# A change to a kernel

A Trainium2 kernel in raw Bass. Each change is traced through the code before it is run; then its result is given, and at the end why.

## The inputs

The reference program's inputs, by name, type and shape:

~~~text
x: float32 [6250, 256]
src: int32 [200000]
dst: int32 [200000]
L0_gnn_W1: float32 [256, 256]
L0_gnn_att_src1: float32 [4, 64]
L0_gnn_att_dst1: float32 [4, 64]
L0_gnn_b1: float32 [256]
L0_gnn_W2: float32 [256, 256]
L0_gnn_att_src2: float32 [1, 256]
L0_gnn_att_dst2: float32 [1, 256]
L0_gnn_b2: float32 [256]
L0_ffn_gate_w: float32 [256, 8]
L0_ffn_gate_b: float32 [8]
L0_ffn_W1: float32 [8, 256, 512]
L0_ffn_b1: float32 [8, 512]
L0_ffn_W2: float32 [8, 512, 256]
L0_ffn_b2: float32 [8, 256]
~~~

## The kernel

This version passes the check below. Parts that the changes do not touch are left out, as marked.

~~~python
import concourse.bass as bass
from concourse import mybir
from contextlib import ExitStack
F32 = mybir.dt.float32
I32 = mybir.dt.int32
BF16 = mybir.dt.bfloat16
U32 = mybir.dt.uint32
ALU = mybir.AluOpType
ACT = mybir.ActivationFunctionType
AX = mybir.AxisListType
RMAX = bass.bass_isa.ReduceOp.max
P = 128
N = 6250
E = 200000
D = 256
HEADS = 4
HID = 512
EXPERTS = 8
NT = -(-N // P)
LAST = N - (NT - 1) * P
# ... lines 21 to 24 left out
ST = 8
SPLIT = 14
SETS = 4
PAIRS = (WINDOWS + NT - 1 + NT) // 2
STEPS = -(-2 * PAIRS // (SETS * ST)) * SETS
ITEMS = STEPS * ST
# ... lines 31 to 36 left out
SLOT_TILES = (2 * N + EXPERTS * (P - 1)) // P
SLOT_TILES += SLOT_TILES % 2
SLOTS = SLOT_TILES * P
CLEAR = -(-SLOTS // STEPS)
AHEAD = 2
class Done:
    def __init__(self, eng, sem, base=0):
        self.eng, self.sem, self.base, self.n = eng, sem, base, 0
    def then_wait(self, instruction, carrier=None, before=0):
        self.n += 1
        instruction.then_inc(self.sem, 1)
        self.eng.wait_ge(self.sem, self.base + self.n)
        if carrier is not None:
# ... lines 50 to 52 left out
        self.eng, self.ops, self.cell, self.sem = eng, vector_or_gpsimd, cell, sem
# ... lines 54 to 62 left out
        for way in range(ways):
# ... lines 64 to 66 left out
def number(step):
    return isinstance(step, int)
def early(step):
    return number(step) and step < 2
def build(nc, x, src, dst, w1, a_src1, a_dst1, b1, w2, a_src2, a_dst2, b2,
          gate_w, gate_b, fw1, fb1, fw2, fb2, out):
    with ExitStack() as ctx:
# ... lines 74 to 79 left out
        keep.minus_node = k("minus_node", [P, 1], F32)
# ... lines 81 to 84 left out
        keep.home = k("home", [P, NT], F32)
        keep.spare = k("spare_home", [P, SLOT_TILES], F32)
        keep.bank = [ctx.enter_context(nc.psum_tensor(f"bank{n}", [P, 512], F32)) for n in range(8)]
        keep.acc = k("acc", [P, NT + 1, D + HEADS], F32)
# ... lines 89 to 92 left out
        keep.loc_row = dram("loc_row", [BLOCKS * P, W], BF16)
        keep.tile_row = dram("tile_row", [BLOCKS, P], I32)
        keep.table = [dram("table1", [NT * P, D + HEADS], F32), dram("table2", [NT * P, D + 1], F32)]
        keep.x_padded = dram("x_padded", [NT * P, D], F32)
        keep.mid = dram("mid_x", [NT * P, D], F32)
        keep.sent = dram("sent", [STEPS * CLEAR, D + 1], F32)
        keep.back = dram("back", [(2 * NT + SLOT_TILES) * P, D], F32)
        keep.expert_row = dram("expert_row", [1, P], I32)
        with ExitStack() as edge_ctx:
            eb = keep.within(edge_ctx)
            eb.src_idx = eb.sb("src_idx", [P, ITEMS, G], I32)
            eb.dst_loc = eb.sb("dst_loc", [P, ITEMS, G], F32)
            eb.tile_of = eb.sb("tile_of", [1, BLOCKS * P], I32)
            eb.sd = eb.sb("sd", [P, NT, 2 * HEADS], F32)
            eb.du = eb.sb("du", [P, NT + 1, 2 * HEADS], F32)
            eb.du3 = eb.sb("du3", [P, NT + 1, 3, 2 * HEADS], BF16)
            eb.wx = eb.sb("wx", [P, 2, D + 2 * HEADS], F32)
# ... lines 110 to 115 stand in the diff
            shift_phase(nc, keep, eb, 1, HEADS)
            edge_phase(nc, keep, eb, 1, HEADS, b1=b1, x=x)
            shift_phase(nc, keep, eb, 2, 1)
            edge_phase(nc, keep, eb, 2, 1, b2=b2, gate_w=gate_w, clear=keep.sent)
        keep.clear_semaphores()
        with ExitStack() as ffn_ctx:
            fb = keep.within(ffn_ctx)
# ... lines 123 to 129 left out
            fb.table_of = fb.sb("expert_and_row_of", [1, 2 * SLOT_TILES], I32)
# ... lines 131 to 133 left out
class Buffers:
    def __init__(self, nc, ctx, sems=None):
        self.nc, self.ctx = nc, ctx
        self.sems = [] if sems is None else sems
    def within(self, ctx):
        return Buffers(self.nc, ctx, self.sems)
    def sb(self, name, shape, dt):
        return self.ctx.enter_context(self.nc.sbuf_tensor(name, shape, dt))
    def sem(self, name):
        self.sems.append(self.nc.alloc_semaphore(name=name))
        return self.sems[-1]
    def clear_semaphores(self):
        self.nc.clear_and_free_semaphores(list(self.sems))
        self.nc.all_engine_barrier()
        self.sems.clear()
def start_phase(nc, kp, eb, x, src, dst, weights):
    main = E // W
    rest = E - main * W
    rows = WROWS // SPLIT
    R = D + HEADS
    C = D + 2 * HEADS
    SETS = 4
    TURN_2, COPY_2, FOLD_2, KEEP_2 = 1, 2, 3, 4
# ... lines 157 to 162 stand in the diff
        firstf = b.sb("firstf", [rows, SPLIT], F32)
        pad_src = b.sb("pad_src", [1, WROWS * W - E], I32)
        pad_dst = b.sb("pad_dst", [1, WROWS * W - E], I32)
        low = b.sb("low", [P, NT + 1], F32)
        item = b.sb("item", [P, BLOCKS], F32)
        below = b.sb("below", [rows, NT + 1, SPLIT], F32)
        count = b.sb("count", [rows, NT + 1], F32)
# ... lines 170 to 197 left out
        xt = b.sb("xt", [P, XSETS + 1, D], F32)
# ... lines 199 to 235 left out
        xt_zeroed = b.sem("xt_zeroed")
# ... lines 237 to 251 left out
        place = lambda t: XSETS if t == NT - 1 else t % XSETS
        with nc.Block() as block:
            @block.gpsimd
            def _(pool):
                done = Done(pool, pool_done)
                done.then_wait(nc.gpsimd.memset(kp.ident[:, :], 0.0))
                nc.gpsimd.affine_select(out=kp.ident[:, :], in_=kp.ident[:, :], compare_op=ALU.not_equal, fill=1.0,
                                        base=0, pattern=[[-1, P]], channel_multiplier=1).then_inc(const_done, 1)
                nc.gpsimd.iota(kp.col[:, :], [[1, P]], base=0, channel_multiplier=0,
                               allow_small_or_imprecise_dtypes=True).then_inc(const_done, 1)
                nc.gpsimd.iota(kp.minus_node[:, :], [[0, 1]], base=0, channel_multiplier=-1,
                               allow_small_or_imprecise_dtypes=True).then_inc(const_done, 1)
                nc.gpsimd.iota(low[:, :], [[P, NT + 1]], base=0, channel_multiplier=0,
                               allow_small_or_imprecise_dtypes=True).then_inc(const_done, 1)
                nc.gpsimd.iota(item[:, :], [[P, BLOCKS]], base=0, channel_multiplier=1,
                               allow_small_or_imprecise_dtypes=True).then_inc(const_done, 1)
                nc.gpsimd.iota(low_key[:, 0:NT], [[P, NT]], base=0, channel_multiplier=0,
                               allow_small_or_imprecise_dtypes=True).then_inc(const_done, 1)
                nc.gpsimd.iota(low_key[:, NT:NT + 1], [[0, 1]], base=0, channel_multiplier=P,
                               allow_small_or_imprecise_dtypes=True).then_inc(const_done, 1)
                nc.gpsimd.iota(place_of[:, 0:1], [[0, 1]], base=-NT * P, channel_multiplier=P,
                               allow_small_or_imprecise_dtypes=True).then_inc(const_done, 1)
                nc.gpsimd.iota(tile_id[:, :], [[0, 1]], base=0, channel_multiplier=1,
                               allow_small_or_imprecise_dtypes=True).then_inc(const_done, 1)
                nc.gpsimd.iota(item_row[:, :], [[1, BLOCKS * P]], base=0, channel_multiplier=0,
                               allow_small_or_imprecise_dtypes=True).then_inc(const_done, 1)
                nc.gpsimd.iota(kp.node[:, :], [[0, 1]], base=0, channel_multiplier=1,
                               allow_small_or_imprecise_dtypes=True).then_inc(const_done, 1)
                nc.gpsimd.iota(kp.node_rows[:, :], [[0, 1]], base=0, channel_multiplier=P,
# ... lines 281 to 287 stand in the diff
                done.then_wait(nc.gpsimd.memset(kp.lower[:, :], 1.0))
                nc.gpsimd.affine_select(out=kp.lower[:, :], in_=kp.lower[:, :], compare_op=ALU.is_gt, fill=0.0,
                                        base=0, pattern=[[1, P]], channel_multiplier=-1).then_inc(const_done, 1)
                def gather(blk):
                    if blk >= 2:
                        pool.wait_ge(val_ready, 2 * (blk - 1))
                    for n, table in enumerate((kp.src_win, kp.dst_win)):
                        pool.indirect_dma_start(raw[:, blk % 2, n, :], None, table,
                                                bass.IndirectOffsetOnAxis(win_i[:, blk:blk + 1], 0)).then_inc(
                                                    raw_in[blk % 2], 16)
                def store(t):
                    pool.wait_ge(kept, t + 1)
                    pool.dma_start(kp.table[0][t * P:(t + 1) * P, :], kp.acc[:, t, 0:R]).then_inc(table_out, 16)
                for t in range(NT):
# ... lines 302 to 305 left out
                    if t in BLOCK_AT and BLOCK_AT.index(t) + 2 < BLOCKS:
                        gather(BLOCK_AT.index(t) + 2)
# ... lines 308 to 310 left out
            def _(sp):
                def load(t):
                    if t % 2 == 1:
                        return
                    if t >= XSETS:
                        sp.wait_ge(y_ready, min(t - XSETS + 2, NT))
                    pair = t // 2 % (XSETS // 2)
                    if t == NT - 1:
                        sp.dma_start(xt[0:LAST, XSETS, :], x[t * P:N, :]).then_inc(x_in[pair], 16)
                    else:
                        sp.dma_start(xt[:, place(t):place(t) + 2, :],
                                     x[t * P:(t + 2) * P, :].rearrange("(a p) d -> p a d", p=P)).then_inc(x_in[pair], 16)
                sp.wait_ge(xt_zeroed, 1)
                for t in range(SETS):
                    load(t)
# ... lines 326 to 333 left out
                for t in range(SETS, XSETS):
                    load(t)
# ... lines 336 to 342 left out
                for t in range(XSETS, NT):
                    load(t)
# ... lines 345 to 347 left out
                    if t - 9 in BLOCK_AT:
                        blk = BLOCK_AT.index(t - 9)
                        sp.wait_ge(loc_ready, blk + 1)
                        sp.dma_start(kp.loc_row[blk * P:(blk + 1) * P, :], loc16[:, blk % 2, :]
                                     ).then_inc(loc_written[blk % 2], 16)
                for blk in range(BLOCKS):
                    if BLOCK_AT[blk] + 9 >= NT:
                        sp.wait_ge(loc_ready, blk + 1)
                        sp.dma_start(kp.loc_row[blk * P:(blk + 1) * P, :], loc16[:, blk % 2, :]
# ... lines 357 to 364 left out
            def _(dve):
# ... lines 366 to 368 left out
                def begin_norm(t):
                    way = t % SETS
                    dve.wait_ge(x_in[t // 2 % (XSETS // 2)], (t // XSETS + 1) * 16)
                    first_done.then_wait(nc.vector.bn_stats(st[:, way, :], xt[:, place(t), :]))
                    nc.vector.bn_aggr(mv[:, way, :], st[:, way, :]).then_inc(var_ready, 1)
                def end_norm(t):
# ... lines 375 to 380 left out
                    ts(y[:, way, :], xt[:, place(t), :], mv[:, way, 0:1], rs[:, way:way + 1], ALU.subtract, ALU.mult
# ... lines 382 to 386 left out
                def widen_att():
# ... lines 388 to 391 left out
                    nc.vector.tensor_tensor(wide_vec[:, :].rearrange("r (h f) -> r h f", h=HEADS),
                                            vec[0][:, :].unsqueeze(1).to_broadcast([2 * HEADS, HEADS, D // HEADS]),
                                            own[:, :].unsqueeze(2).to_broadcast([2 * HEADS, HEADS, D // HEADS]),
# ... lines 395 to 406 left out
                def count_windows():
# ... lines 408 to 410 left out
                    done.then_wait(tt(below[:, :, :], firstf[:, :].unsqueeze(1).to_broadcast([rows, NT + 1, SPLIT]),
                                      low[0:rows, :].unsqueeze(2).to_broadcast([rows, NT + 1, SPLIT]), ALU.is_lt))
# ... lines 413 to 453 left out
                nc.vector.memset(xt[:, XSETS, :], 0.0).then_inc(xt_zeroed, 1)
# ... lines 455 to 459 left out
                nc.vector.memset(kp.acc[:, NT, :], 0.0)
# ... lines 461 to 471 left out
                for t in range(NT):
# ... lines 473 to 487 left out
                    if t in BLOCK_AT:
                        plan_block(BLOCK_AT.index(t))
            @block.tensor
            def _(pe):
# ... lines 492 to 568 left out
                for t in range(NT):
# ... lines 570 to 585 left out
                    if t in BLOCK_AT:
                        turn_block(BLOCK_AT.index(t))
            @block.scalar
            def _(act):
                def root(t):
                    act.wait_ge(var_ready, t + 1)
                    nc.scalar.activation(rs[:, t % SETS:t % SETS + 1], mv[:, t % SETS, 1:2], ACT.Sqrt, bias=eps[:, 0:1]
# ... lines 593 to 598 left out
                def keep(t):
                    act.wait_ge(product, t + 1)
                    nc.scalar.copy(kp.acc[:, t, 0:R], prod[t % 2][:, 0:R]).then_inc(kept, 1)
                    nc.scalar.copy(eb.sd[:, t, :], prod[t % 2][:, D:C]).then_inc(sd_kept, 1)
                def keep_block(blk):
                    act.wait_ge(plan_turned, blk + 1)
                    few = min(P, ITEMS - blk * P)
                    for n, dest in enumerate((eb.src_idx, eb.dst_loc)):
                        nc.scalar.copy(dest[:, blk * P:blk * P + few, 0],
                                       kp.bank[4 + 2 * (blk % 2) + n][:, 0:few]).then_inc(plan_stored, 1)
                for n, (w, a_src, a_dst) in enumerate(weights):
                    H = heads_of[n]
                    for c_ in range(2):
                        act.dma_start(wx[n][:, c_, 0:D], w[c_ * P:(c_ + 1) * P, :]).then_inc(w_in[n], 16)
# ... lines 613 to 618 stand in the diff
                root(2)
                copy_turned(1)
                for t in range(NT):
                    if t + 3 < NT:
                        root(t + 3)
# ... lines 624 to 629 stand in the diff
                    if t in BLOCK_AT:
                        keep_block(BLOCK_AT.index(t))
                act.wait_ge(plan_stored, 2 * BLOCKS)
                act.wait_ge(kept, NT)
                act.wait_ge(sd_kept, NT)
def shift_phase(nc, kp, eb, layer, heads):
    H = heads
    R = D + H
    with ExitStack() as ctx:
# ... lines 639 to 669 left out
        with nc.Block() as block:
            @block.gpsimd
            def _(pool):
                for s in range(AHEAD):
                    for n in range(ST):
                        pool.indirect_dma_start(eb.rows[:, s, n, 0:R], None, kp.table[layer - 1],
                                                bass.IndirectOffsetOnAxis(eb.src_idx[:, s * ST + n, 0:1], 0)
# ... lines 677 to 680 left out
                with pool.If(is_wide > 0):
                    met.after_waits(0)
                    with pool.Fori(0, ITEMS) as i:
                        pool.wait_ge(idx_ready, i + 1)
                        met.after_waits(i + 1)
                        for g in range(G):
                            pool.indirect_dma_start(row[:, g, :], None, kp.table[layer - 1],
                                                    bass.IndirectOffsetOnAxis(idx[:, g:g + 1], 0)).then_inc(row_in, 16)
# ... lines 689 to 716 left out
            def _(dve):
# ... lines 718 to 721 left out
                nc.vector.tensor_tensor(ends[0:LAST, 0:H], ends[0:LAST, 0:H], eb.sd[0:LAST, NT - 1, 0:H], ALU.max)
                done.then_wait(nc.vector.tensor_tensor(ends[0:LAST, H:2 * H], ends[0:LAST, H:2 * H],
                                                       eb.sd[0:LAST, NT - 1, 0:H], ALU.min))
# ... lines 725 to 736 left out
                done.then_wait(nc.vector.tensor_copy(
                    eb.seg[:, 0:NT, 0:H], all_ends[:, 0:H].unsqueeze(1).to_broadcast([P, NT, H])))
                dve.wait_ge(wide_ready, 1)
                is_wide = dve.value_load(wide[0:1, 0:1], min_val=0, max_val=1)
                with dve.If(is_wide > 0):
# ... lines 742 to 745 left out
                    with dve.Fori(0, ITEMS) as i:
                        slow.base, slow.n = i * (1 + 2 * G), 0
                        t = dve.value_load(eb.tile_of[0:1, bass.ds(i, 1)], min_val=0, max_val=NT)
                        slow.then_wait(nc.vector.tensor_tensor(
                            pen[:, :, :], kp.col[:, :].unsqueeze(1).to_broadcast([P, G, P]),
                            eb.dst_loc[:, i, :].unsqueeze(2).to_broadcast([P, G, P]), ALU.is_equal))
# ... lines 752 to 789 left out
                nc.vector.tensor_copy(kp.acc[:, 0:NT, D:D + H], ws[:, :, 0:H])
                own = kp.acc[:, 0:NT, 0:D].rearrange("p t (h f) -> p t h f", h=H)
                done.then_wait(nc.vector.tensor_tensor(
                    own, own, ws[:, :, 0:H].unsqueeze(3).to_broadcast([P, NT, H, D // H]), ALU.mult))
def edge_phase(nc, kp, eb, layer, heads, b1=None, x=None, b2=None, gate_w=None, clear=None):
    H = heads
    R = D + H
    table = kp.table[layer - 1]
    PIECES = 2
    PIECE = ST // PIECES
    PAIR = 2
# ... lines 801 to 807 stand in the diff
        idx = b.sb(f"idx_{layer}", [P, SETS, ST], I32)
# ... lines 809 to 815 stand in the diff
        rows_in = eb.rows_in[layer - 1]
        hit_ready = b.sem(f"hit_ready_{layer}")
        loc_in = [b.sem(f"loc_in{j}_{layer}") for j in range(2)]
        gap_ready = b.sem(f"gap_ready_{layer}")
        hit_t_ready = b.sem(f"hit_t_ready_{layer}")
        spread = b.sem(f"du_spread_{layer}")
        arg_done = b.sem(f"arg_dve_done_{layer}")
# ... lines 823 to 828 left out
        weight = kp.bank[0][:, 0:ST * H].rearrange("p (n h) -> p n h", n=ST)
        col = kp.bank[1][:, 0:P]
        du_edge = kp.bank[1][:, P:P + ST * 2 * H].rearrange("p (n c) -> p n c", n=ST)
# ... lines 832 to 844 left out
        yt = b.sb(f"tile_yt_{layer}", [P, D], F32)
        if first_layer:
            share = kp.bank[1][:, 448:448 + HEADS]
            bias = b.sb("b1_column", [P, 2], F32)
            minus_bias = b.sb("minus_b1", [P, 2], F32)
            neg = b.sb("tile_neg", [P, D], F32)
            signs_ready = b.sem("tile_signs_ready")
# ... lines 852 to 858 stand in the diff
            b2_all = kp.bank[1][:, 256:256 + D]
            gate = b.sb("gate", [P, 2, EXPERTS], F32)
            xt = b.sb("tile_x", [P, D], F32)
            mid = b.sb("tile_mid", [P, D], F32)
            st = b.sb("tile_st", [P, 6], F32)
            mv = b.sb("tile_mv", [P, 2], F32)
            rs = b.sb("tile_rs", [P, 2], F32)
# ... lines 866 to 877 left out
        def rides(turn, lag=LAG):
            return not number(turn) or turn >= lag
        zeros = b.sb(f"zeros_{layer}", [P, D + 1], F32)
        zeros_ready = b.sem(f"zeros_ready_{layer}")
        sent_zeroed = b.sem(f"sent_zeroed_{layer}")
        with nc.Block() as block:
            @block.sync
# ... lines 885 to 898 stand in the diff
                    t = tile_at(k)
                    sp.wait_ge(kept, k * 2 + 2)
                    sp.dma_start(kp.table[1][bass.ds(t * P, P), :], kp.acc[:, t, 0:D + 1]).then_inc(table_out, 16)
                def load_x(k):
                    t = tile_at(k)
                    if not number(k) or k >= 1:
                        sp.wait_ge(mid_begun, k)
                    sp.dma_start(xt[:, :], kp.x_padded[bass.ds(t * P, P), :]).then_inc(x_in, 16)
                def store_mid(k):
                    t = tile_at(k)
# ... lines 909 to 918 stand in the diff
                        load_x(turn - LAG)
                    if not first_layer and way == 2 and rides(turn, LAG + 1):
                        store_mid(turn - LAG - 1)
# ... lines 922 to 929 stand in the diff
                steps(sp, STEPS, step, SETS, peeled=PEELED)
                if first_layer:
# ... lines 932 to 950 stand in the diff
                        rows_freed = pool.snap(freed, min_val=2, max_val=2 * STEPS)
                    pool.wait_ge(idx_ready, s + 1 - AHEAD)
                    if not number(s):
                        pool.wait_ge(summed, rows_freed)
                        pool.reg_add(freed, freed, 2)
                    elif s >= SETS:
                        pool.wait_ge(summed, (s - SETS + 1) * 2)
                    for n in range(ST):
                        pool.indirect_dma_start(rows[:, way, n, 0:R], None, table,
                                                bass.IndirectOffsetOnAxis(idx[:, way, n:n + 1], 0)).then_inc(
                                                    rows_in[way], 16)
                steps(pool, STEPS, gather, SETS)
            @block.scalar
            def _(act):
                def stage(s, way, turn):
# ... lines 966 to 976 stand in the diff
                        act.wait_ge(spread, s - 1)
                    if not number(s) or s >= 4:
                        act.wait_ge(summed, (s - 3) * 2)
                    nc.scalar.activation(hit_t[:, way % 2, :, :].rearrange("p n e -> p (n e)"), gap[:, :], ACT.Relu,
                                         bias=kp.ones[:, 0:1], scale=-1.0).then_inc(hit_t_ready, 1)
                def weigh(s, way):
# ... lines 983 to 988 left out
                def tile_at(k):
                    return act.value_load(eb.order[0:1, bass.ds(k, 1)], min_val=0, max_val=NT - 1)
                def part_signs(k):
                    act.wait_ge(turned, k + 1)
                    for c in range(2):
                        half = slice(c * P, (c + 1) * P)
                        nc.scalar.activation(neg[:, half], side[:, half], ACT.Relu, bias=minus_bias[:, c:c + 1],
                                             scale=-1.0)
                        last = nc.scalar.activation(side[:, 256 + c * P:256 + (c + 1) * P], side[:, half], ACT.Relu,
                                                    bias=bias[:, c:c + 1])
# ... lines 999 to 1001 left out
                def keep_product(k):
                    t = tile_at(k)
                    act.wait_ge(product, k + 1)
                    nc.scalar.copy(kp.acc[:, t, 0:D + 1], side[:, 0:D + 1]).then_inc(kept, 1)
                    nc.scalar.copy(eb.sd[:, t, 0:2], side[:, D:D + 2]).then_inc(kept, 1)
                def share_sum(k):
                    t = tile_at(k)
                    act.wait_ge(share_ready, k + 1)
                    nc.scalar.activation(side[:, 256:256 + D], kp.acc[:, t, 0:D], ACT.Copy, scale=share[:, 0:1]
# ... lines 1011 to 1014 left out
                def keep_y(k):
                    t = tile_at(k)
                    act.wait_ge(turn_ready, k + 1)
                    nc.scalar.copy(kp.acc[:, t, 0:D], y[:, :]).then_inc(y_kept, 1)
# ... lines 1019 to 1024 left out
                def ride(way, turn):
                    if first_layer and way == 1 and rides(turn):
                        part_signs(turn - LAG)
                    if first_layer and way == 3 and rides(turn):
                        keep_product(turn - LAG)
                    if not first_layer and way == 0 and rides(turn, LAG + 1):
                        keep_logits(turn - LAG - 1)
                    if not first_layer and way == 0 and rides(turn):
                        share_sum(turn - LAG)
                    if not first_layer and way == 1 and rides(turn):
                        root(turn - LAG)
                    if not first_layer and way == 3 and rides(turn):
                        keep_y(turn - LAG)
                def step(s, way, turn):
# ... lines 1039 to 1045 stand in the diff
                for first in range(AHEAD, 3):
                    stage(first, first, 0)
                make_hit_t(0, 0, 0)
                make_hit_t(1, 1, 0)
                weigh(0, 0)
                steps(act, STEPS, step, SETS, peeled=PEELED)
                if first_layer:
# ... lines 1053 to 1064 left out
            def _(pe):
                t_regs = [pe.alloc_register(f"pe_tile{m}_{layer}") for m in range(ST)]
                def spread_du(s, way):
                    pe.load(t_regs, eb.tile_of[0:1, bass.ds(s * ST, ST)])
# ... lines 1069 to 1071 left out
                    for n in range(ST):
# ... lines 1073 to 1076 left out
                    if early(s):
# ... lines 1078 to 1087 left out
                def turn_tile(k):
                    pe.wait_ge(turn_ready, k + 1)
                    if not number(k) or k >= 1:
                        if first_layer:
# ... lines 1092 to 1095 left out
                def multiply(k):
                    pe.wait_ge(yt_ready, k + 1)
                    for c in range(2):
                        if first_layer:
# ... lines 1100 to 1104 left out
                def ride(way, turn):
                    if first_layer and way == 1 and rides(turn):
                        turn_tile(turn - LAG)
                    if first_layer and way == 3 and rides(turn):
                        multiply(turn - LAG)
                    if not first_layer and way == 0 and rides(turn, LAG + 1):
                        multiply(turn - LAG - 1)
                    if not first_layer and way == 3 and rides(turn):
                        turn_tile(turn - LAG)
                def step(s, way, turn):
                    ride(way, turn)
                    sum_rows(s, way, 0)
                    if not number(s) or s + 2 < STEPS:
# ... lines 1118 to 1121 left out
                if not first_layer:
                    pe.wait_ge(small_in, 32)
                steps(pe, STEPS, step, SETS, peeled=PEELED)
                if first_layer:
# ... lines 1126 to 1132 left out
            def _(dve):
                t_regs = [dve.alloc_register(f"dve_tile{m}_{layer}") for m in range(ST)]
                def make_hit(s, way, pair):
                    some = slice(pair * PAIR, (pair + 1) * PAIR)
                    nc.vector.tensor_tensor(
                        hit[:, way, some, :], col.unsqueeze(1).to_broadcast([P, PAIR, P]),
                        eb.dst_loc[:, bass.ds(s * ST + pair * PAIR, PAIR), :].to_broadcast([P, PAIR, P]),
                        ALU.is_equal).then_inc(hit_ready, 1)
                def keep_du(s, way):
                    if early(s):
# ... lines 1143 to 1147 left out
                    spread_out = du_bank[:, 0:ST * 6 * H].rearrange("p (n k c) -> p n c k", n=ST, k=3)
                    nc.vector.tensor_reduce(du_edge, spread_out, AX.X, ALU.add).then_inc(du_kept, 1)
                def make_arg(s, way, turn, stage):
                    a = arg[:, way % 2, :, :]
                    if stage == 0:
                        dve.wait_ge(du_kept, s + 1)
                        dve.wait_ge(rows_in[way], (turn + 1) * (16 * ST))
# ... lines 1155 to 1162 left out
                def scale_rows(s, way, piece):
# ... lines 1164 to 1167 left out
                    nc.vector.tensor_tensor(
                        r, r, weight[:, some, :].unsqueeze(3).to_broadcast([P, PIECE, H, D // H]), ALU.mult
                    ).then_inc(scaled, 1)
                def tiles_of(s):
                    dve.load(t_regs, eb.tile_of[0:1, bass.ds(s * ST, ST)])
                    return [dve.snap(t_regs[n], min_val=0, max_val=NT) for n in range(0, ST, PAIR)]
                def add_sum(s, m, tiles):
# ... lines 1175 to 1178 left out
                    nc.vector.tensor_tensor(kp.acc[:, t, 0:R], kp.acc[:, t, 0:R], sum_bank[m][:, 0:R], ALU.add
                                            ).then_inc(added, 1)
                def tile_at(k):
                    return dve.value_load(eb.order[0:1, bass.ds(k, 1)], min_val=0, max_val=NT - 1)
                def begin_share(k, t):
                    nc.vector.tensor_scalar(plus_tiny[:, 0:H], kp.acc[:, t, D:D + H], 1e-16, None, ALU.add
                                            ).then_inc(rest_done, 1)
                def end_share(k):
                    dve.wait_ge(rest_done, k + 1)
                    done = nc.vector.reciprocal(share, plus_tiny[:, 0:H])
                    done.then_inc(share_done if first_layer else share_ready, 1)
                def share_out(k, t):
# ... lines 1191 to 1193 left out
                    nc.vector.tensor_tensor(
                        y[:, :].rearrange("p (h f) -> p h f", h=H),
                        kp.acc[:, t, 0:D].rearrange("p (h f) -> p h f", h=H),
                        share.unsqueeze(2).to_broadcast([P, H, D // H]), ALU.mult).then_inc(turn_ready, 1)
# ... lines 1198 to 1203 left out
                def begin_mid(k):
# ... lines 1205 to 1208 left out
                    nc.vector.tensor_tensor(mid[:, :], xt[:, :], side[:, 256:256 + D], ALU.add).then_inc(mid_begun, 1)
# ... lines 1210 to 1227 left out
                def step(s, way, turn):
                    follows = not number(s) or s >= 1
                    ahead = not number(s) or s + 1 < STEPS
                    far = not number(s) or s + 2 < STEPS
# ... lines 1232 to 1234 left out
                    joins = first_layer and way == 2 and rides(turn)
                    mids = not first_layer and way == 1 and rides(turn)
                    norms = not first_layer and way == 2 and rides(turn)
# ... lines 1238 to 1256 left out
                    if shares and first_layer:
# ... lines 1258 to 1299 left out
                nc.vector.tensor_copy(col, kp.col[:, :]).then_inc(zeros_ready, 1)
                nc.vector.memset(zeros[:, :], 0.0).then_inc(zeros_ready, 1)
                dve.wait_ge(zeros_ready, 2)
                if first_layer:
                    dve.wait_ge(small_in, 16)
                    nc.vector.tensor_single_scalar(minus_bias[:, :], bias[:, :], -1.0, ALU.mult)
# ... lines 1306 to 1308 left out
                for first in range(2):
                    for pair in range(ST // PAIR):
                        make_hit(first, first, pair)
# ... lines 1312 to 1316 left out
                steps(dve, STEPS, step, SETS, peeled=PEELED)
                tiles = tiles_of(STEPS - 1)
                for m in range(2 * HALF):
                    add_sum(STEPS - 1, m, tiles)
                dve.wait_ge(added, 2 * HALF * STEPS)
                if first_layer:
# ... lines 1323 to 1336 left out
def expert_phase(nc, kp, fb, gate_b, fw1, fw2, fb1, fb2):
    X = EXPERTS
    T = SLOT_TILES
    HC = HID // P
    RING = 4
    FIRST = 8
    with ExitStack() as ctx:
        b = kp.within(ctx)
        xe = b.sb("xe", [P, 2, D + 1], F32)
        home = b.sb("xe_home", [P, RING], I32)
# ... lines 1347 to 1371 left out
        at = b.sb("slot_at", [P, NT, X], F32)
# ... lines 1373 to 1377 left out
        base = b.sb("base", [P, X], F32)
# ... lines 1379 to 1408 left out
        with nc.Block() as block:
            @block.sync
            def _(sp):
                sp.dma_start(gb[:, :], gate_b.unsqueeze(0).to_broadcast([P, X])).then_inc(gb_in, 16)
# ... lines 1413 to 1415 left out
                sp.dma_start(fb.b1[:, :, :], fb1.unsqueeze(0).to_broadcast([P, X, HID])).then_inc(fb.loads, 16)
                sp.dma_start(fb.b2[:, :, :], fb2.unsqueeze(0).to_broadcast([P, X, D])).then_inc(fb.loads, 16)
                def load(k, way, turn):
                    j, after = way % 2, (way + 7) // 2
                    row = sp.value_load(fb.table_of[0:1, bass.ds(k + T, 1)], min_val=0, max_val=(T - 1) * P)
                    if not early(k):
                        sp.wait_ge(x_turned, k - 1)
                        sp.wait_ge(home_ready, k - 1)
                    if not number(k) or turn * 4 + after < NT:
                        sp.wait_ge(second_sent[after % 4], (turn + after // 4 + 1) * 16)
                    sp.dma_start(xe[:, j, :], kp.sent[bass.ds(row, P), :]).then_inc(x_in[j], 16)
                def load_mid(t):
                    sp.dma_start(kp.acc[:, t, 0:D], kp.mid[bass.ds(t * P, P), :]).then_inc(mid_in, 16)
                def load_both(k, way, turn):
                    load(k, way, turn)
# ... lines 1431 to 1441 left out
                for k in range(turns * 8, T):
                    load(k, k % 8, k // 8)
# ... lines 1444 to 1446 left out
            @block.gpsimd
            def _(pool):
                def send_first(t):
                    few = LAST if t == NT - 1 else P
                    pool.indirect_dma_start(kp.sent, bass.IndirectOffsetOnAxis(fb.slot[0:few, 0, t:t + 1], 0),
                                            kp.acc[0:few, t, 0:D + 1], None).then_inc(first_sent[t % SENDS], 16)
# ... lines 1453 to 1459 stand in the diff
                        pool.wait_ge(second_sent[t % 4], 16 * (t // 4))
                    pool.indirect_dma_start(kp.sent, bass.IndirectOffsetOnAxis(fb.slot[0:few, 1, t:t + 1], 0),
                                            kp.acc[0:few, t, 0:D + 1], None).then_inc(second_sent[t % 4], 16)
                def send(t):
                    if t < NT:
                        send_second(t)
                    if t + SENDS < NT:
                        send_first(t + SENDS)
                def store(k):
# ... lines 1469 to 1471 left out
                    pool.indirect_dma_start(kp.back, bass.IndirectOffsetOnAxis(home[:, way:way + 1], 0),
# ... lines 1473 to 1485 left out
            def _(pe):
                def expert(k):
                    return pe.value_load(fb.table_of[0:1, bass.ds(k, 1)], min_val=0, max_val=EXPERTS - 1)
                def turn_x(k, j, pair):
                    pe.wait_ge(x_in[j], (pair + 1) * 16)
                    if not early(k):
# ... lines 1492 to 1496 left out
                def up(k, j, pair):
                    pe.wait_ge(xet_ready, k + 1)
                    if not early(k):
# ... lines 1500 to 1505 left out
                def turn_h(k, j, pair):
                    pe.wait_ge(gelu_ready, k + 1)
                    if not early(k):
# ... lines 1509 to 1513 left out
                def down(k, j, pair):
                    pe.wait_ge(hidt_ready, k + 1)
                    if not early(k):
# ... lines 1517 to 1538 left out
                def step(k, j, pair):
                    if not number(k) or k + 1 < T:
                        up(k + 1, 1 - j, pair + j)
                    if not number(k) or k + 2 < T:
                        turn_x(k + 2, j, pair + 1)
                    turn_h(k, j, pair)
                    if not number(k) or k >= 1:
                        down(k - 1, 1 - j, pair - 1 + j)
# ... lines 1547 to 1549 left out
            def _(dve):
                def expert(k):
                    return dve.value_load(fb.table_of[0:1, bass.ds(k, 1)], min_val=0, max_val=EXPERTS - 1)
                def bias_h(k, j):
                    e = expert(k)
                    dve.wait_ge(up_done, k + 1)
                    if not early(k):
# ... lines 1557 to 1559 left out
                def copy_h(k, j):
                    dve.wait_ge(h_turned, k + 1)
                    if not early(k):
                        dve.wait_ge(down_done, k - 1)
                    nc.vector.tensor_copy(hidt[:, j, :], kp.bank[4 + j][:, :]).then_inc(hidt_ready, 1)
                def bias_y(k, j, pair):
                    e = expert(k)
                    dve.wait_ge(down_done, k + 1)
                    if not early(k):
                        dve.wait_ge(y_out[j], pair * 16)
                    nc.vector.tensor_tensor(ye[:, j, :], kp.bank[6 + j][:, 0:D], fb.b2[:, e, :], ALU.add
                                            ).then_inc(y_ready, 1)
                def find_home(k, way, turn):
                    j, pair = way % 2, turn * 2 + way // 2
                    dve.wait_ge(x_in[j], (pair + 1) * 16)
                    if not number(k) or k >= RING:
                        dve.wait_ge(y_out[j], (pair - 1) * 16)
                    nc.vector.tensor_scalar(home[:, way:way + 1], xe[:, j, D:D + 1],
                                            kp.spare[:, k:k + 1] if number(k) else kp.spare[:, bass.ds(k, 1)], None, ALU.max
# ... lines 1579 to 1581 left out
                over_e = lambda a: a.unsqueeze(2).to_broadcast([P, NT, X])
                over_t = lambda a: a.unsqueeze(1).to_broadcast([P, NT, X])
                nc.vector.memset(zero[:, :], 0.0)
                dve.wait_ge(gb_in, 16)
                nc.vector.tensor_copy(kp.acc[:, 0:NT, D], kp.home[:, :]).then_inc(homes_ready, 1)
# ... lines 1587 to 1603 left out
                done.then_wait(ts(valid[:, :], kp.node[:, :], float(LAST), None, ALU.is_lt))
# ... lines 1605 to 1617 left out
                done.then_wait(tt(base[:, :], last_tile[:, :], n_f[:, :], ALU.subtract))
                done.then_wait(ts(base[:, :], base[:, :], float(P), None, ALU.mult))
                done.then_wait(tt(at[:, :, :], cum[:, :, :], tot[:, :, :], ALU.subtract))
                done.then_wait(tt(at[:, :, :], at[:, :, :], over_t(base[:, :]), ALU.add))
                done.then_wait(tt(at[:, :, :].rearrange("p t e -> p (t e)"),
                                  at[:, :, :].rearrange("p t e -> p (t e)"), kp.bank[0][:, 0:NT * X], ALU.add))
                for a in range(2):
                    done.then_wait(tt(tmp[:, :, :], at[:, :, :], one[:, a, :, :], ALU.mult))
# ... lines 1626 to 1631 left out
                tt(pick_own[:, 0, :], own[:, :], base[0:T, :], ALU.mult)
# ... lines 1633 to 1637 left out
                done.then_wait(tt(filled[:, :, :], cum[0:T, :, :], own[:, :].unsqueeze(1).to_broadcast([T, NT, X]),
# ... lines 1639 to 1659 left out
                def step(k, way, turn):
                    j, pair = way % 2, turn * 2 + way // 2
# ... lines 1662 to 1664 left out
                    if not number(k) or k >= 1:
                        bias_y(k - 1, 1 - j, pair - 1 + j)
# ... lines 1667 to 1671 left out
            def _(act):
                def copy_x(k, j):
                    act.wait_ge(x_turned, k + 1)
                    if not early(k):
# ... lines 1676 to 1684 left out
                def step(k, j, pair):
# ... lines 1686 to 1689 left out
def combine_phase(nc, kp, fb, out):
    with ExitStack() as ctx:
        b = kp.within(ctx)
        SETS = 7
        got = b.sb("got", [P, SETS, 2, D], F32)
        got_in = [b.sem(f"got_in{j}") for j in range(SETS)]
        weighed = b.sem("second_weighed")
        added = b.sem("first_added")
        ready = b.sem("out_ready")
        stored = b.sem("out_stored")
        few = lambda t: LAST if number(t) and t == NT - 1 else P
        at = lambda t, rows: slice(t * P, t * P + rows) if number(t) else bass.ds(t * P, P)
        with nc.Block() as block:
            @block.sync
            def _(sp):
# ... lines 1705 to 1712 stand in the diff
                def store(t, j, turn):
                    pool.wait_ge(ready, t + 1)
                    pool.dma_start(out[at(t, few(t)), :], kp.acc[0:few(t), t, 0:D]).then_inc(stored, 16)
                for t in range(NT):
                    store(t, t % SETS, t // SETS)
                pool.wait_ge(stored, 16 * NT)
# ... lines 1719 to 1725 stand in the diff
            @block.vector
# ... lines 1727 to 1733 stand in the diff
                    dve.wait_ge(added, t + 1)
                    nc.vector.tensor_tensor(m, m, got[0:few(t), j, 1, :], ALU.add).then_inc(ready, 1)
                steps(dve, NT, add, SETS)
_INS = ['x', 'src', 'dst', 'L0_gnn_W1', 'L0_gnn_att_src1', 'L0_gnn_att_dst1', 'L0_gnn_b1', 'L0_gnn_W2',
        'L0_gnn_att_src2', 'L0_gnn_att_dst2', 'L0_gnn_b2', 'L0_ffn_gate_w', 'L0_ffn_gate_b', 'L0_ffn_W1',
        'L0_ffn_b1', 'L0_ffn_W2', 'L0_ffn_b2']
def kernel(**inputs):
# ... lines 1741 to 1750 left out
    args.append(nc.dram_tensor("out_0", (N, D), _mybir.dt.float32, kind="ExternalOutput").ap())
# ... lines 1752 to 1754 left out
~~~

## The check

Each version is built for the chip and then run in the instruction-level simulator with its race detector on. The run must end, and the outputs must be finite and agree with the reference within bounds. A version can fail by a data race, a semaphore race, a deadlock, NaN or inf, wrong values, a read of memory that it has not written, or a refusal by the build. The simulator fills memory that was never written with NaN and refuses most reads of bytes that still belong to an earlier tile. The race detector takes semaphore waits and drains, with what follows from them, as order. Queue order serves between TensorE's matmuls and transposes, except in the row-tile case below; on another engine it does not order a compute instruction's write after an earlier compute instruction's read, whatever the distance. It also counts as data races, when nothing orders them, two engines on one PSUM bank and 32-partition quadrant, reads included; two matmuls from different row tiles of one tiling mode into one bank and quadrant; and two Pool instructions in which different Q7 cores both read or both write the same 16 partitions, the cores being counted from each operand's start partition. A wait on an engine's compute instruction covers its earlier compute instructions. Most reads of SBUF or PSUM bytes last written under another tensor's name are refused, padding included.

## Change 1, to the kernel above

~~~diff
--- before.py
+++ after.py
@@ -110,6 +110,7 @@
             eb.wx2 = eb.sb("wx2", [P, 2, D + 2], F32)
             eb.order = eb.sb("tile_order", [1, NT], I32)
             eb.seg = eb.sb("seg", [P, NT + 1, HEADS], F32)
+            eb.x_copied = eb.sem("x_copied")
             start_phase(nc, keep, eb, x, src, dst, ((w1, a_src1, a_dst1), (w2, a_src2, a_dst2)))
             eb.rows = eb.sb("rows", [P, SETS, ST, D + HEADS], F32)
             eb.rows_in = [[eb.sem(f"rows_in{j}_{layer}") for j in range(SETS)] for layer in (1, 2)]
@@ -157,6 +158,7 @@
     COUNT_AT, RANK_AT, ITEMS_AT = 3, 5, 9
     BLOCK_AT = [12 + 35 * blk // 12 for blk in range(BLOCKS)]
     XSETS = 8
+    COPY_AT = [20, 24, 28, 32, 36]
     with ExitStack() as ctx:
         b = kp.within(ctx)
         first = b.sb("first", [rows, SPLIT * W], I32)
@@ -281,7 +283,7 @@
                                allow_small_or_imprecise_dtypes=True).then_inc(const_done, 1)
                 nc.gpsimd.iota(kp.down[:, :], [[-1, EXPERTS]], base=EXPERTS, channel_multiplier=0,
                                allow_small_or_imprecise_dtypes=True).then_inc(const_done, 1)
-                nc.gpsimd.iota(kp.home[:, :], [[P, NT]], base=SLOT_TILES * P, channel_multiplier=1,
+                nc.gpsimd.iota(kp.home[:, :], [[2 * P, NT]], base=SLOT_TILES * P, channel_multiplier=2,
                                allow_small_or_imprecise_dtypes=True).then_inc(const_done, 1)
                 nc.gpsimd.iota(kp.spare[:, :], [[P, SLOT_TILES]], base=0, channel_multiplier=1,
                                allow_small_or_imprecise_dtypes=True).then_inc(const_done, 1)
@@ -613,6 +615,7 @@
                     for m, a in enumerate((a_src, a_dst)):
                         act.dma_start(vec[n][m * H:(m + 1) * H, :], a).then_inc(att_in[n], 16)
                 act.wait_ge(xt_zeroed, 2)
+                act.dma_start(kp.x_padded[N:NT * P, :], xt[LAST:P, XSETS, :]).then_inc(eb.x_copied, 16)
                 root(0)
                 root(1)
                 copy_turned(0)
@@ -624,6 +627,12 @@
                     keep(t)
                     if t + 2 < NT:
                         copy_turned(t + 2)
+                    if t in COPY_AT:
+                        few = N // len(COPY_AT)
+                        at = COPY_AT.index(t) * few
+                        if at == 0:
+                            act.wait_ge(eb.x_copied, 16)
+                        act.dma_start(kp.x_padded[at:at + few, :], x[at:at + few, :]).then_inc(eb.x_copied, 16)
                     if t == ITEMS_AT + 1:
                         act.wait_ge(tile_turned, 1)
                         nc.scalar.copy(tile_i[:, :], kp.bank[5][0:BLOCKS, 0:P]).then_inc(tile_kept, 1)
@@ -801,7 +810,6 @@
     HALF = ST // PAIR // 2
     LAG = 4
     PEELED = LAG + 1
-    PER_TURN = N // 50
     first_layer = layer == 1
     with ExitStack() as ctx:
         b = kp.within(ctx)
@@ -809,7 +817,7 @@
         rows = eb.rows
         hit = b.sb(f"hit_{layer}", [P, SETS, ST, P], F32)
         hit_t = b.sb(f"hit_t_{layer}", [P, 2, ST, P], BF16)
-        loc = b.sb(f"loc_{layer}", [P, 2, ST * P], BF16)
+        loc = b.sb(f"loc_{layer}", [P, 2, 2, ST * P], BF16)
         gap = b.sb(f"gap_{layer}", [P, ST * P], BF16)
         arg = b.sb(f"arg_{layer}", [P, 2, ST, H], F32)
         idx_ready = b.sem(f"idx_ready_{layer}")
@@ -852,7 +860,6 @@
             share_done = b.sem("tile_share_done")
             exp_ready = b.sem("tile_exp_ready")
             table_out = b.sem("table2_out")
-            x_copied = b.sem("x_copied")
         else:
             share = b.sb("tile_share", [P, 1], F32)[:, 0:1]
             b2_row = b.sb("b2_row", [P, D], F32)
@@ -885,14 +892,10 @@
             def _(sp):
                 if clear is not None:
                     sp.wait_ge(zeros_ready, 2)
-                def load(s, way, turn):
-                    if not early(s):
-                        sp.wait_ge(gap_ready, s - 1)
-                    step_rows = kp.loc_row[bass.ds(s * ST, ST), :]
-                    sp.dma_start(loc[:, way, :], step_rows.rearrange("i w -> (i w)").unsqueeze(0).to_broadcast(
-                        [P, ST * P])).then_inc(loc_in[way], 16)
-                    if clear is not None:
-                        sp.dma_start(clear[bass.ds(s * CLEAR, CLEAR), :], zeros[0:CLEAR, :]).then_inc(sent_zeroed, 16)
+                def clear_rows(s):
+                    sp.dma_start(clear[bass.ds(s * CLEAR, 2 * CLEAR), :].rearrange("(a p) f -> p a f", a=2),
+                                 zeros[0:CLEAR, :].unsqueeze(1).to_broadcast([CLEAR, 2, D + 1])
+                                 ).then_inc(sent_zeroed, 16)
                 def tile_at(k):
                     return sp.value_load(eb.order[0:1, bass.ds(k, 1)], min_val=0, max_val=NT - 1)
                 def store_table(k):
@@ -909,10 +912,10 @@
                     sp.wait_ge(mid_ready, k + 1)
                     sp.dma_start(kp.mid[bass.ds(t * P, P), :], mid[:, :]).then_inc(mid_out, 16)
                 def step(s, way, turn):
-                    load(s, way % 2, turn * 2 + way // 2)
-                    if first_layer and way == 0 and (not number(turn) or 1 <= turn <= N // PER_TURN):
-                        sp.dma_start(kp.x_padded[bass.ds((turn - 1) * PER_TURN, PER_TURN), :],
-                                     x[bass.ds((turn - 1) * PER_TURN, PER_TURN), :]).then_inc(x_copied, 16)
+                    if clear is not None and way % 2 == 0:
+                        if not number(s) or s >= SETS:
+                            sp.wait_ge(gap_ready, s - 2)
+                        clear_rows(s)
                     if first_layer and way == 3 and rides(turn, LAG + 1):
                         store_table(turn - LAG - 1)
                     if not first_layer and way == 1 and rides(turn):
@@ -922,8 +925,6 @@
                 with nc.allow_non_contiguous_dma(reason="a bias along the partitions; gate weights, 8 columns"):
                     if first_layer:
                         sp.dma_start(bias[:, :], b1.rearrange("(c p) -> p c", p=P)).then_inc(small_in, 16)
-                        sp.wait_ge(zeros_ready, 2)
-                        sp.dma_start(kp.x_padded[N:NT * P, :], zeros[0:NT * P - N, 0:D]).then_inc(x_copied, 16)
                     else:
                         sp.dma_start(gate[:, :, :], gate_w.rearrange("(c p) e -> p c e", p=P)).then_inc(small_in, 16)
                         sp.dma_start(b2_row[:, :], b2.unsqueeze(0).to_broadcast([P, D])).then_inc(small_in, 16)
@@ -932,19 +933,28 @@
                     for k in range(NT - 2, NT):
                         store_table(k)
                     sp.wait_ge(table_out, 16 * NT)
-                    sp.wait_ge(x_copied, 16 * (N // PER_TURN + 1))
+                    sp.wait_ge(eb.x_copied, 16 * 6)
                 else:
                     load_x(NT - 1)
                     store_mid(NT - 2)
                     store_mid(NT - 1)
                     sp.wait_ge(mid_out, 16 * NT)
                 if clear is not None:
-                    sp.wait_ge(sent_zeroed, 16 * STEPS)
+                    sp.wait_ge(sent_zeroed, 8 * STEPS)
             @block.gpsimd
             def _(pool):
                 freed = pool.alloc_register(f"pool_rows_freed_{layer}")
                 pool.reg_mov(freed, 2)
+                def load_loc(s, way):
+                    if not number(s) or s >= SETS:
+                        pool.wait_ge(gap_ready, s - 2)
+                    two_steps = kp.loc_row[bass.ds(s * ST, 2 * ST), :]
+                    pool.dma_start(loc[:, way // 2, :, :].rearrange("p a e -> p (a e)"),
+                                    two_steps.rearrange("i w -> (i w)").unsqueeze(0).to_broadcast([P, 2 * ST * P])
+                                  ).then_inc(loc_in[way // 2], 16)
                 def gather(s, way, turn):
+                    if way % 2 == 0:
+                        load_loc(s, way)
                     if number(s) and s < AHEAD:
                         return
                     if not number(s):
@@ -966,11 +976,11 @@
                     if not number(s) or s >= SETS:
                         act.wait_ge(rows_in[way], turn * (16 * ST))
                     nc.scalar.copy(idx[:, way, :], eb.src_idx[:, bass.ds(s * ST, ST), 0]).then_inc(idx_ready, 1)
-                def make_hit_t(s, way, pair):
-                    act.wait_ge(loc_in[way % 2], (pair + 1) * 16)
+                def make_hit_t(s, way, turn):
+                    act.wait_ge(loc_in[way // 2], (turn + 1) * 16)
                     if not number(s) or s >= 1:
                         act.wait_ge(hit_t_ready, s)
-                    nc.scalar.activation(gap[:, :], loc[:, way % 2, :], ACT.Abs, bias=kp.minus_node[:, 0:1]
+                    nc.scalar.activation(gap[:, :], loc[:, way // 2, way % 2, :], ACT.Abs, bias=kp.minus_node[:, 0:1]
                                          ).then_inc(gap_ready, 1)
                     act.wait_ge(gap_ready, s + 1)
                     if number(s) and 2 <= s < 4:
@@ -1039,7 +1049,7 @@
                     if not number(s) or s + 3 < STEPS:
                         stage(s + 3, (way + 3) % SETS, turn + (way + 3) // SETS)
                     if not number(s) or s + 2 < STEPS:
-                        make_hit_t(s + 2, (way + 2) % SETS, turn * 2 + (way + 2) // 2)
+                        make_hit_t(s + 2, (way + 2) % SETS, turn + (way + 2) // SETS)
                     if not number(s) or s + 1 < STEPS:
                         weigh(s + 1, (way + 1) % SETS)
                     ride(way, turn)
@@ -1453,7 +1463,7 @@
                 def send_second(t):
                     few = LAST if t == NT - 1 else P
                     pool.wait_ge(first_sent[t % SENDS], 16 * (t // SENDS + 1))
-                    nc.gpsimd.iota(kp.acc[:, t, D:D + 1], [[0, 1]], base=(SLOT_TILES + NT + t) * P, channel_multiplier=1,
+                    nc.gpsimd.iota(kp.acc[:, t, D:D + 1], [[0, 1]], base=(SLOT_TILES + 2 * t) * P + 1, channel_multiplier=2,
                                    allow_small_or_imprecise_dtypes=True).then_inc(home_moved, 1)
                     pool.wait_ge(home_moved, t + 1)
                     if t >= 4:
@@ -1705,8 +1715,9 @@
                 def load(t, j, turn):
                     if not number(t) or t >= SETS:
                         sp.wait_ge(ready, t - SETS + 1)
-                    for a in range(2):
-                        sp.dma_start(got[0:few(t), j, a, :], kp.back[bass.ds((t + a * NT + SLOT_TILES) * P, few(t)), :]).then_inc(got_in[j], 16)
+                    sp.dma_start(got[0:few(t), j, :, :],
+                                 kp.back[bass.ds((2 * t + SLOT_TILES) * P, 2 * few(t)), :].rearrange(
+                                     "(p a) d -> p a d", a=2)).then_inc(got_in[j], 16)
                 steps(sp, NT, load, SETS)
             @block.gpsimd
             def _(pool):
@@ -1719,7 +1730,7 @@
             @block.scalar
             def _(act):
                 def weigh(t, j, turn):
-                    act.wait_ge(got_in[j], (turn + 1) * 32)
+                    act.wait_ge(got_in[j], (turn + 1) * 16)
                     nc.scalar.activation(got[0:few(t), j, 1, :], got[0:few(t), j, 1, :], ACT.Copy,
                                          scale=fb.pick[0:few(t), t, 1:2]).then_inc(weighed, 1)
                 steps(act, NT, weigh, SETS)
@@ -1727,7 +1738,7 @@
             def _(dve):
                 def add(t, j, turn):
                     m = kp.acc[0:few(t), t, 0:D]
-                    dve.wait_ge(got_in[j], (turn + 1) * 32)
+                    dve.wait_ge(got_in[j], (turn + 1) * 16)
                     nc.vector.scalar_tensor_tensor(m, got[0:few(t), j, 0, :], fb.pick[0:few(t), t, 0:1], m, ALU.mult, ALU.add
                                                    ).then_inc(added, 1)
                     dve.wait_ge(weighed, t + 1)
~~~

### Trace

1. The hunks, in order.
- `eb.x_copied`: a semaphore that now outlives `start_phase`.
- `COPY_AT = [20, 24, 28, 32, 36]`: five copy points.
- `kp.home` iota: step 2P, multiplier 2.
- Act in `start_phase`: a DMA from `xt[LAST:P, XSETS, :]` to `x_padded[N:NT * P]`, then five x copies, with one wait of 16.
- `PER_TURN` and the layer-local `x_copied` removed; `loc` becomes [P, 2, 2, 1024] BF16.
- Sync in `edge_phase`: `load` removed, `clear_rows` every second step, the x copies removed; final waits 96 and `8 * STEPS`.
- Pool: `load_loc` in `gather`. Act: `make_hit_t` indexes `loc_in[way // 2]` with target `(turn + 1) * 16`.
- `send_second`: new iota. Combine: one load per tile, `got_in` waits of 16.

2. Constants. NT = 49, LAST = 6250 - 6144 = 106, SLOT_TILES = 13516 // 128 = 105, made 106. Layer 1 stores tiles at `turn - LAG - 1` and finishes with `range(NT - 2, NT)`. The loop therefore covers tiles 0..46, turns reach 51, and STEPS = 208. ITEMS = 1664, and `BLOCK_AT` spans 12 to 47 for 13 blocks, which agrees. CLEAR = ceil(13568 / 208) = 66.

3. Does the DMA of the zero rows read zeros? The vector engine writes `nc.vector.memset(xt[:, XSETS, :], 0.0).then_inc(xt_zeroed, 1)`, and act has passed `act.wait_ge(xt_zeroed, 2)`. Whatever the second increment is, both must have arrived. The load of tile 48 writes `xt[0:LAST, XSETS, :]`, partitions 0..105, while the DMA reads 106..127, so the bytes are disjoint. The destination is 6272 - 6250 = 22 rows, and the source has 22 partitions.

4. Can `xt` be given away while that DMA still reads it? At t = 20, `at == 0` and act executes `act.wait_ge(eb.x_copied, 16)`. Only one DMA has incremented the semaphore by then, so 16 means that all its data landed. `xt` stays allocated until `start_phase` ends, after t = 48.

5. Are the x copies complete? few = 6250 // 5 = 1250, with starts 0, 1250, 2500, 3750, 5000 and end 6250. Increments total 16 + 5 * 16 = 96, and layer 1 sync waits `16 * 6`. No copy overlaps another or the 22 rows. The printed reader, `load_x`, runs in layer 2, beyond that wait. The printed lines clear semaphores only after both edge phases, so the count survives. `few` in `keep_block` is its own local, so the new outer `few` does not disturb it.

6. Does anything need the removed `sp.wait_ge(zeros_ready, 2)` in layer 1? Its only sync reader of `zeros` went with it. The vector engine keeps its own wait, and layer 2 keeps `if clear is not None: sp.wait_ge(zeros_ready, 2)` before any clear.

7. `load_loc`, first trips. s = 0: the call comes before the `s < AHEAD` return, so it loads steps 0 and 1 into `loc[:, 0]` and `loc_in[0]` becomes 16. s = 1 does nothing. s = 2 loads steps 2 and 3 into half 1, `loc_in[1]` = 16. s = 4 waits for gap_ready 2, meaning the activations of steps 0 and 1 have completed and read half 0. Middle, s = 100, way 0, turn 25: it waits for 98, steps 0..97 finished, and overwrites steps 96 and 97. Last, s = 206, way 2: it waits for 204, replacing 202 and 203. Rows 1648..1663 of 1664 are read, so it is in bounds.

8. Does act wait for the right load? `make_hit_t(0, 0, 0)` and `(1, 1, 0)` want `loc_in[0]` at 16. In step 2 the call is s = 4, way 0, turn 0 + 4 // 4 = 1, target 32: the second load. Step 3 gives s = 5, way 1, turn 1, also 32. Step 205 (way 1, turn 51) gives s = 207, way 3, turn 51, target 832 = 52 loads. Could the next load fill part of the count? The next load on the same semaphore is issued only after both steps of the half were read, so no two are in flight together.

9. Can the move to the Pool queue close a cycle? Act step s needs loc of s + 2, issued when Pool has passed `gather(s + 1)`. That gather needs idx_ready at s and summed at 2(s - 2). idx_ready s comes from `stage(s + 1)`, in act step s - 2. The sum is weaker than what act awaits in the same `make_hit_t(s + 2)`: `summed, (s - 3) * 2` with s + 2 gives 2(s - 1). `load_loc(s + 2)` needs gap_ready s, step s - 1, made in act step s - 3. At the start, `gather(3)` needs idx_ready 2, from `stage(3)` in act step 0, ahead of act step 2. No edge points forward.

10. Symbolic s in `gather`: `freed` starts at 2, which equals `(4 - SETS + 1) * 2`, so the first symbolic step is 4 and an unconditional wait of s - 2 is non-negative. Is the Pool DMA legal? It is BF16 to BF16. The destination view is dim 0 partitions plus a contiguous run of 2048 elements, and the source repeats, which the Trainium skill's DMA page allows for a source. Space grows by 4 KiB in the edge phase. The largest printed tensors there, acc 52000, rows 33280 and hit 16384 bytes, are far below 208 KiB together; the full sum includes lines left out.

11. Clearing: even s writes rows 66s to 66s + 131; at s = 206 the end is 13596 + 132 = 13728 = STEPS * CLEAR. Sixty-six partitions times two cover it. `zeros` is read with a repeated dimension and the destination names each row once. 104 DMAs give 1664 = 8 * 208. Sync's wait on gap_ready s - 2 only paces it. Removing the layer 1 pacing leaves `store_table` on `kept`; layer 2 `load_x` keeps `mid_begun` and `store_mid` keeps `mid_ready`.

12. Homes. First expert: 13568 + 256t + 2p; second: `(SLOT_TILES + 2 * t) * P + 1` + 2p, the same plus one. The maximum address is 13568 + 12288 + 211 = 26067 for sent rows, within (98 + 106) * 128 = 26112, exact in fp32. First homes are even and second homes odd, so none coincide. `ALU.max` against `spare`, at most 13567, still picks the home. Each iota still follows the wait on `first_sent`, so the earlier DMA has finished reading column D.

13. Combine. Tile t reads rows (2t + 106) * 128 onward, 2 * few(t) of them, split `(p a)`: p gets 2p in a = 0 and 2p + 1 in a = 1, matching `fb.pick` columns 0 and 1. Tile 48 reads 212 rows, all sent. One DMA per turn gives 16, and act and vector both wait `(turn + 1) * 16`. Act writes a = 1 while vector reads a = 0, and `weighed` comes before vector reads a = 1. Reuse waits for `ready` at t - 6, the last read of the slot. `(2 * t + SLOT_TILES) * P` on a symbolic t is integer arithmetic of the kind used elsewhere; the left-multiplied form is not otherwise printed, a small residual doubt.

14. Weighing. No fault was found. The riskiest new access is the Pool overwrite of a `loc` half, closed by `pool.wait_ge(gap_ready, s - 2)`. The next is the `xt` read, closed by the wait for 16 at t = 20. The forecast is that the version passes, with the doubt resting on omitted lines.

Verdict before the run: it passes the check (chance of passing: 88 in 100).

### Result

The version passed the check. It also gave the right result on a Trainium2 chip.

## Why change 1 passed

A near version failed with a data race:

~~~text
RaceCondition: Single-core race (core 0)
WRITE(loc_1) without proper synchronization with prior op READ(xt) that updates x_copied to 16, but this WRITE only waited on x_copied >= 0. Both are SDMA packets (numbered per (queue, engine) ring, over the whole run, in the order their producers registered them): prior is packets on HWDGE queue of Activation (qActDynamicHW) engines 0,1,2,3,4,5,6,7,8,9,10 (#8 on engine 0); current is packets on SWDGE queue 0 (qPoolDynamic) engines 0,1,2,3,4,5,6,7,8,9,10,11,12,13,14,15 (#92 on engine 0): different DMA queues, and nothing but a waited semaphore orders packets across queues. Remedy: wait the ear [cut]
[cut]
~~~

From that version to this one:

~~~diff
--- before.py
+++ after.py
@@ -631,4 +631,6 @@
                         few = N // len(COPY_AT)
                         at = COPY_AT.index(t) * few
+                        if at == 0:
+                            act.wait_ge(eb.x_copied, 16)
                         act.dma_start(kp.x_padded[at:at + few, :], x[at:at + few, :]).then_inc(eb.x_copied, 16)
                     if t == ITEMS_AT + 1:
~~~

The easy place to break is the 22-row zero DMA, `act.dma_start(kp.x_padded[N:NT * P, :], xt[LAST:P, XSETS, :])`. It reads `xt`, which belongs to `start_phase`, but it now counts on `eb.x_copied`. The only other printed wait on that semaphore is `sp.wait_ge(eb.x_copied, 16 * 6)`, at the end of layer 1's edge phase. By then `loc_1` can own `xt`'s bytes, and `load_loc` has long been writing them from the Pool queue.

The line that holds is `act.wait_ge(eb.x_copied, 16)` under `if at == 0`, at t = 20. Only the zero DMA has been issued on the semaphore by then, so 16 can mean nothing else. The DMA page states that the full 16 means all data landed.

The near version lacks exactly that wait. Its message names READ(xt) "that updates x_copied to 16" and WRITE(loc_1), which "only waited on x_copied >= 0". The read ran on engines 0 to 10, eleven of them. That fits 22 rows by the page's rule for k. The rule that decides, from the message, is that nothing but a waited semaphore orders packets across queues. The five x copies never touch `xt`, so their later wait is sufficient.

The trace in hindsight. The forecast was right. Step 4 decided it: it asked whether `xt` could be given away under the DMA, and closed that with the wait for 16 at t = 20, the very line the near version lacks. Recounted: 22 rows, 1250 per copy, 96 on `x_copied`, 832 on `loc_in`, 13728 cleared rows, top home 26067 below 26112. Step 14 ranks the `loc` overwrite above the `xt` read; the near run shows that the `xt` read was a real hazard, while dropping `pool.wait_ge(gap_ready, s - 2)` was not run. The pass settles the doubt on `(2 * t + SLOT_TILES) * P` in step 13 and the space total left unformed in step 10. Step 3 leaned on the second `xt_zeroed` increment, which is not printed.

To carry over. When a DMA out of a phase's SBUF buffer counts on a semaphore that outlives the phase, check that its full count is waited for before the buffer is released, and that no other DMA can help fill that count.
